# A change to a kernel

A Trainium2 kernel in Tile for eight cores. Each change is traced through the code before it is run; then its result is given, and at the end why.

## The inputs

From the reference program:

~~~python
kernel_name = 'mk_adj_resnorm_d2_adj_512_d5411a'
~~~

The reference program's inputs, by name, type and shape, before any split over the cores:

~~~text
x: bfloat16 [4096, 512]
adj: bfloat16 [4096, 4096]
L0_gnn_Wq: bfloat16 [512, 512]
L0_gnn_bq: bfloat16 [512]
L0_gnn_Wk: bfloat16 [512, 512]
L0_gnn_bk: bfloat16 [512]
L0_gnn_Wv: bfloat16 [512, 512]
L0_gnn_bv: bfloat16 [512]
L1_gnn_W1: bfloat16 [512, 128]
L1_gnn_b1: bfloat16 [128]
L1_gnn_W2: bfloat16 [128, 512]
L1_gnn_b2: bfloat16 [512]
~~~

## The kernel

This version passes the check below.

~~~python
from concourse import mybir
import concourse.bass as bass
from concourse.masks import make_identity
from concourse.dve_ops import TENSOR_ADD_SAT
from concourse.libnrt import PhysicalAddress, get_dma_mask_from_physical, logical_to_physical_core_id
BF = mybir.dt.bfloat16
F32 = mybir.dt.float32
I32 = mybir.dt.int32
ALU = mybir.AluOpType
AF = mybir.ActivationFunctionType
ENG = mybir.EngineType
CORES = ("core_a", "core_b", "hbm")
GROUPS = [list(range(8))]
EPS = 1e-5
HALF_SCALE = 0.5 / 512 ** 0.5
LAG = 10
NM = 32 - LAG
WARM = 6
NS = 30
CLAMP = 35.0
SUM_LO, SUM_HI = 1e-20, 1e30
PARTIES = [(0, (1, 2)), (0, (4, 5, 6)), (0, (3, 7)),
           (1, (0, 1, 2)), (1, (4, 5, 6)), (1, (3, 7)),
           (2, (0, 1, 2)), (2, (4, 5, 6)), (2, (3, 7)),
           (3, (0, 1, 2, 3, 4, 5, 6)), (3, (7,))]
def party(v, rank):
    k = [u == v and rank in ranks for u, ranks in PARTIES].index(True)
    return k if k < 4 else 4 + k
def input_shard_spec():
    return {"adj": (CORES, None), "L0_gnn_Wk": (None, CORES)}
def kernel(tc, ins, outs):
    nc = tc.nc
    x, adj = ins["x"], ins["adj"]
    out = outs[0]
    with tc.sbuf_pool(name="keep", bufs=1) as keep, tc.psum_pool(name="ps", bufs=8) as ps:
        def bank(shape, dt, name):
            return ps.tile(shape, dt, name=name, tag="bank")
        stage_cm = tc.sbuf_pool(name="stage", bufs=1)
        stage = stage_cm.__enter__()
        wq = keep.tile([128, 4, 512], BF, name="wq", tag="a")
        wk = stage.tile([128, 4, 64], BF, name="wk")
        xo = stage.tile([128, 4, 512], BF, name="xo")
        xs = stage.tile([128, 512], BF, name="xs")
        xq = stage.tile([128, 3, 4, 128], BF, name="xq")
        bq = stage.tile([128, 4], BF, name="bq")
        nc.scalar.dma_start(out=bq[:], in_=ins["L0_gnn_bq"][:].rearrange("(p k) -> p k", k=4))
        pid = nc.scalar.partition_id()
        def x_tiles(p):
            half = nc.s_assert_within(p >> 2, 0, 1)
            quarter = nc.s_assert_within(p & 3, 0, 3)
            v = x[:, :].rearrange("(s q p u) d -> q u p s d", s=4, q=2, u=4)
            return v[bass.ds(half, 1), bass.ds(quarter, 1)].rearrange("q u p s d -> p (q u s) d")
        nc.scalar.dma_start(out=xs[:], in_=x_tiles(pid)[:, 0, :])
        nc.scalar.dma_start(out=xo[:], in_=x[bass.ds(pid * 512, 512), :].rearrange("(p v) d -> p v d", v=4))
        eps = keep.tile([128, 1], F32, name="eps")
        nc.vector.memset(eps[:], EPS)
        e0 = stage.tile([128, 1], F32, name="e0")
        nc.scalar.activation(e0[:], eps[:], AF.Exp)
        nc.sync.dma_start(out=wk[:], in_=ins["L0_gnn_Wk"][:, :].rearrange("(p k) d -> p k d", k=4))
        for k in (0, 2):
            nc.sync.dma_start(out=wq[:, k:k + 2, :], in_=ins["L0_gnn_Wq"][:, :].rearrange("(p k) d -> p k d", k=4)[:, k:k + 2, :])
        ident = keep.tile([128, 128], BF, name="ident")
        make_identity(nc, ident[:])
        ones = keep.tile([128, 128], BF, name="ones")
        nc.vector.memset(ones[:], 1.0)
        warm = stage.tile([128, 512], BF, name="warm", tag="bv_r")
        nc.vector.memset(warm[:], 0.0)
        warm_ps = bank([128, 512], F32, "warm_ps")
        for _ in range(WARM):
            nc.tensor.matmul(warm_ps[:], lhsT=warm[:, 0:128], rhs=warm[:], start=True, stop=True)
        XT = keep.tile([128, 32, 512], BF, name="XT", tag="xt")
        xn = keep.tile([128, 32, 512], BF, name="xn")
        adjT = keep.tile([128, 32, 512], BF, name="adjT")
        PT = keep.tile([128, 32, 512], BF, name="PT")
        acc = keep.tile([128, 2, 512], F32, name="acc")
        nc.gpsimd.memset(acc[:], 0.0)
        qT = keep.tile([128, 4, 512], BF, name="qT")
        xoT = stage.tile([128, 4, 512], BF, name="xoT", tag="c")
        wvt = keep.tile([128, 4, 512], BF, name="wvt")
        w1 = keep.tile([128, 4, 128], BF, name="w1")
        w2 = keep.tile([128, 512], BF, name="w2")
        b1b = keep.tile([128, 128], BF, name="b1b")
        b2b = keep.tile([128, 512], BF, name="b2b")
        xb = keep.tile([128, 4, 512], F32, name="xb")
        sums = keep.tile([128, 4], F32, name="sums")
        rcp = keep.tile([128, 4], F32, name="rcp")
        ob = [keep.tile([128, 4, 128], BF, name=f"ob{v}") for v in range(4)]
        def load_quads(name, src, c0, as_=None):
            if as_ is None:
                as_ = stage.tile([128, 16, 128], BF, name=name, tag="as", bufs=3)
            for a in range(4):
                c1 = c0 + 128 * a
                nc.sync.dma_start(out=as_[32 * a:32 * a + 32],
                                  in_=src[:, c1:c1 + 128].rearrange("(b c) f -> c b f", c=32))
            return as_
        def load_adj(r, as_=None):
            return load_quads(f"as{r}", adj, 512 * r, as_)
        def xcols(t, d):
            return xn[:, t, :].rearrange("p (q u) -> p u q", u=4)[:, d, :]
        def load_xn(r, lo=0, hi=4):
            nc.sync.dma_start(out=xn[:, 4 * r + lo:4 * r + hi, :],
                              in_=x[512 * r:512 * r + 512, :].rearrange("(p v) d -> p v d", v=4)[:, lo:hi, :])
        def spread(dst, u, as_):
            nc.vector.transpose(out=dst.rearrange("p (b c) -> p b c", c=32),
                                in_=as_[:].rearrange("p b (q u) -> p b u q", u=4)[:, :, u, :])
        sends = {}
        def transpose_tile(s, tp=None):
            xm = stage.tile([128, 512], BF, name=f"xm{s}", tag="xm", bufs=2)
            if s == 0:
                for m in range(4):
                    nc.tensor.transpose(tp[:, m, :], xs[:].rearrange("p (q m) -> p m q", m=4)[:, m, :], ident[:])
                nc.scalar.copy(xm[:], tp[:].rearrange("p m q -> p (m q)"))
            else:
                nc.vector.transpose(out=xm[:].rearrange("p (u b c) -> p u b c", u=4, c=32),
                                    in_=xq[:, s - 1].rearrange("p b (q u) -> p u b q", u=4))
            sends[s] = xm
        def send_tile(cc, s):
            inc = cc.remote_dma_broadcast_einops(XT[:, 8 * s:8 * s + 8, :], sends[s][:], remote_sem=cc.sems[s],
                                                 repeat="R p f -> S p R f")
            cc.wait_inc(cc.sems[s], inc, acquire=[XT[:, 8 * s:8 * s + 8, :]])
        def scores(t, name, sp=None, ms=range(4)):
            if sp is None:
                sp = bank([128, 512], F32, name)
            for m in ms:
                nc.tensor.matmul(sp[:], lhsT=XT[:, t, 128 * m:128 * m + 128], rhs=qT[:, m, :], start=(m == 0), stop=(m == 3))
            return sp
        def row_sums(tag):
            sm = bank([128, 4], F32, f"sum_ps{tag}")
            srcs = [acb[:, h, :] for h in range(2)] + [PT[:, t, :] for t in range(NS, 32)]
            for v in range(4):
                for k, a in enumerate(srcs):
                    nc.tensor.matmul(sm[:, v:v + 1], lhsT=a.rearrange("p (q v) -> p v q", v=4)[:, v, :], rhs=ones[:, 0:1],
                                     start=(k == 0), stop=(k == len(srcs) - 1))
            return sm
        ORDER = {ENG.PE, ENG.DVE, ENG.Activation, ENG.SP}
        ms = stage.tile([128, 8, 256], BF, name="ms", tag="b")
        mu = stage.tile([64, 8, 16], BF, name="mu")
        with tc.collective(replica_groups=GROUPS, sems=6, shared_outs=[XT[:], ms[:], mu[:]]) as cc, tc.manual_schedule(engines=ORDER):
            pid_sp = nc.sync.partition_id()
            table = stage.tile([64, 16], BF, name="table")
            nc.vector.reduce_max(table[:], ident[0:64, 0:64].rearrange("p (j u) -> p j u", u=4), axis=mybir.AxisListType.X)
            pick = stage.tile([64, 4], BF, name="pick")
            nc.vector.reduce_max(pick[:], ident[0:64, 0:64].rearrange("p (j u) -> p u j", u=4), axis=mybir.AxisListType.X)
            mine = stage.tile([128, 64, 4], BF, name="mine")
            mine_u = stage.tile([64, 16], BF, name="mine_u")
            mp = [bank([128, 64], F32, f"mp{d}") for d in range(4)]
            for k in range(4):
                for d in range(4):
                    nc.tensor.matmul(mp[d][:], lhsT=wq[:, k, 128 * d:128 * d + 128], rhs=wk[:, k, :],
                                     start=(k == 0), stop=(k == 3))
            up = bank([64, 1], F32, "up")
            for k in range(4):
                nc.tensor.matmul(up[:], lhsT=wk[:, k, :], rhs=bq[:, k:k + 1], start=(k == 0), stop=(k == 3))
            def evac(on_act, dst, src):
                if on_act:
                    nc.scalar.copy(dst, src)
                else:
                    nc.vector.tensor_copy(dst, src)
            for d in range(4):
                evac(d % 2, mine[:, :, d], mp[d][:])
            uc = stage.tile([64, 1], F32, name="uc")
            nc.vector.tensor_copy(uc[:], up[:])
            nc.vector.tensor_scalar(out=mine_u[:], in0=table[:], scalar1=uc[:], scalar2=0.0, op0=ALU.mult, op1=ALU.add)
            inc = cc.remote_dma_broadcast_einops(ms[:], mine[:].rearrange("p i d -> p (i d)"), remote_sem=cc.sems[4], repeat="R p f -> S p R f")
            cc.wait_inc(cc.sems[4], inc, acquire=[ms[:]])
            inc = cc.remote_dma_broadcast_einops(mu[:], mine_u[:], remote_sem=cc.sems[5], repeat="R p f -> S p R f")
            cc.wait_inc(cc.sems[5], inc, acquire=[mu[:]])
            transpose_tile(0, bank([128, 4, 128], BF, "xt_ps0"))
            send_tile(cc, 0)
            as0 = stage.tile([128, 16, 128], BF, name="as0", tag="as", bufs=3)
            nc.gpsimd.tensor_copy(as0[:, 0, 0:1], sends[0][:, 0:1])
            staged = {0: load_adj(0, as0)}
            xt = x_tiles(pid_sp)
            def load_xq(s):
                for a in range(4):
                    nc.sync.dma_start(out=xq[32 * a:32 * a + 32, s - 1],
                                      in_=xt[:, s, 128 * a:128 * a + 128].rearrange("(b c) f -> c b f", c=32))
            load_xq(1)
            load_xn(0, 0, 2)
            staged[1] = load_adj(1)
            load_xn(0, 2, 4)
            u_sb = keep.tile([128, 4], F32, name="u_sb")
            nc.tensor.matmul(warm_ps[:], lhsT=warm[:, 0:128], rhs=warm[:], start=True, stop=True)
            for d in range(4):
                tp = bank([128, 4, 128], BF, f"xot_ps{d}")
                for v in range(4):
                    nc.tensor.transpose(tp[:, v, :], xo[:, v, 128 * d:128 * d + 128], ident[:])
                evac(d % 2 == 0, xoT[:, d, :].rearrange("p (q v) -> p v q", v=4), tp[:])
            qps = [bank([128, 512], F32, f"qp{m}") for m in range(4)]
            def qmm(m, d):
                nc.tensor.matmul(qps[m][:], lhsT=ms[:].rearrange("p r (j m d) -> p m d (r j)", m=4, d=4)[:, m, d], rhs=xoT[:, d, :],
                                 start=(d == 0), stop=(d == 3))
            for d in range(2):
                for m in range(4):
                    qmm(m, d)
            u_ps = bank([128, 4], F32, "u_ps")
            nc.tensor.matmul(u_ps[:], lhsT=mu[:].rearrange("p r j -> p (r j)"), rhs=pick[:], start=True, stop=True)
            nc.vector.tensor_scalar(out=u_sb[:], in0=u_ps[:], scalar1=HALF_SCALE, scalar2=0.0, op0=ALU.mult, op1=ALU.add)
            for m in range(4):
                qmm(m, 2)
                qmm(m, 3)
                if m % 2:
                    nc.scalar.activation(qT[:, m, :], qps[m][:], AF.Identity, bias=u_sb[:, m:m + 1], scale=HALF_SCALE)
                else:
                    nc.vector.tensor_scalar(out=qT[:, m, :], in0=qps[m][:], scalar1=HALF_SCALE, scalar2=u_sb[:, m:m + 1],
                                            op0=ALU.mult, op1=ALU.add)
            OT = None
            done = 0
            for t in range(32):
                r, u = divmod(t, 4)
                if t == 0:
                    spread(adjT[:, 0, :], 0, staged[0])
                    spread(adjT[:, 1, :], 1, staged[0])
                    bvb = stage.tile([128, 512], BF, name="bvb", tag="bv_r")
                if u == 0:
                    if r:
                        load_xn(r)
                    if r in (1, 3):
                        load_xq(2 + r // 2)
                    if r + 2 < 8:
                        staged[r + 2] = load_adj(r + 2)
                    if r == 3:
                        nc.sync.dma_start(out=bvb[:], in_=ins["L0_gnn_bv"][:].partition_broadcast(128))
                        nc.sync.dma_start(out=b2b[:], in_=ins["L1_gnn_b2"][:].partition_broadcast(128))
                        nc.sync.dma_start(out=b1b[:], in_=ins["L1_gnn_b1"][:].partition_broadcast(128))
                    if r == 6:
                        wv = load_quads("wv", ins["L0_gnn_Wv"], 0)
                    if r == 4:
                        nc.sync.dma_start(out=w1[:], in_=ins["L1_gnn_W1"][:, :].rearrange("(k p) d -> p k d", p=128))
                        nc.sync.dma_start(out=w2[:], in_=ins["L1_gnn_W2"][:, :])
                if t == 0:
                    first = [scores(e, f"s{e}", None, range(3)) for e in range(2)]
                    for e in range(2):
                        scores(e, None, first[e], (3,))
                sp = first[t] if t < 2 else scores(t, f"s{t}")
                if u % 2 == 0:
                    T = stage.tile([128, 2, 512], F32, name=f"T{t}", tag="T", bufs=2)
                nc.vector.custom_op(TENSOR_ADD_SAT, out=T[:, u % 2, :], in0=sp[:], in1=adjT[:, t, :], s0=CLAMP, s1=-3e38)
                if t in (1, 9, 17):
                    transpose_tile(1 + t // 8)
                    send_tile(cc, 1 + t // 8)
                for t2 in () if t == 0 else (2, 3) if t == 1 else (t + 2,) if t < 30 else ():
                    spread(adjT[:, t2, :], t2 % 4, staged[t2 // 4])
                if t in (27, 28, 30, 31):
                    u2 = (27, 28, 30, 31).index(t)
                    spread(wvt[:, u2, :], u2, wv)
                if t >= 30:
                    nc.scalar.activation(PT[:, t, :], T[:, u % 2, :], AF.Exp, scale=2.0)
                elif u % 2:
                    nc.scalar.activation(PT[:, t - 1:t + 1, :], T[:], AF.Exp, scale=2.0)
                    if t == NS - 1:
                        acb = stage.tile([128, 2, 512], BF, name="acb", tag="b")
                    if t < NS:
                        nc.gpsimd.tensor_tensor(out=acb[:] if t == NS - 1 else acc[:], in0=acc[:],
                                                in1=PT[:, t - 1:t + 1, :], op=ALU.add)
                if t == 18:
                    for v in range(4):
                        nc.gpsimd.tensor_tensor(out=xb[:, v, :], in0=xo[:, v, :], in1=bvb[:], op=ALU.add)
                if OT is None and t >= 5:
                    OT = [bank([128, 512], F32, f"OT{d}") for d in range(4)]
                if t >= 5:
                    target = min(NM, (2, 2, 4)[t - 5] if t < 8 else 4 + (t - 7) * (NM - 4) // 22)
                    while done < target:
                        for d in range(4):
                            nc.tensor.matmul(OT[d][:], lhsT=xcols(done, d), rhs=PT[:, done, :],
                                             start=(done == 0), stop=(done == NM - 1))
                        done += 1
                if done == NM and t == 29:
                    ots = keep.tile([128, 4, 512], F32, name="ots", tag="a")
                    for d in range(4):
                        if d % 2:
                            nc.vector.tensor_copy(ots[:, d, :], OT[d][:])
                        else:
                            nc.scalar.copy(ots[:, d, :], OT[d][:])
            assert done == NM, done
        def lag_bank(v):
            return bank([128, 4, 128], F32, f"lag{v}")
        def late_av(lp, v, d_range=range(4), t_range=range(NM, 32)):
            for d in d_range:
                for t in t_range:
                    nc.tensor.matmul(lp[:, d, :], lhsT=xcols(t, d),
                                     rhs=PT[:, t, :].rearrange("p (q v) -> p v q", v=4)[:, v, :],
                                     start=(t == NM), stop=(t == 31))
        def join(v, lp):
            nc.vector.tensor_tensor(out=ob[v][:], in0=lp[:], in1=ots[:].rearrange("p d (q v) -> p d v q", v=4)[:, :, v, :],
                                    op=ALU.add)
        with tc.manual_schedule(engines={ENG.PE}):
            lps = [lag_bank(v) for v in range(4)]
            for ts in (range(NM, 30), range(30, 32)):
                for v in range(4):
                    late_av(lps[v], v, (0,), ts)
            sm = row_sums("a")
            nc.vector.tensor_copy(sums[:], sm[:])
            ok = keep.tile([128, 4], BF, name="ok")
            ok2 = keep.tile([128, 4], BF, name="ok2")
            nc.vector.tensor_scalar(out=ok[:], in0=sums[:], scalar1=SUM_LO, scalar2=1.0, op0=ALU.is_ge, op1=ALU.mult)
            nc.vector.scalar_tensor_tensor(out=ok2[:], in0=sums[:], scalar=SUM_HI, in1=ok[:], op0=ALU.is_le, op1=ALU.mult)
            late_av(lps[0], 0, (1, 2, 3))
            join(0, lps[0])
            okp = bank([1, 1], F32, "ok_ps")
            for v in range(4):
                nc.tensor.matmul(okp[:], lhsT=ok2[:, v:v + 1], rhs=ones[:, 0:1], start=(v == 0), stop=(v == 3))
            flag = keep.tile([1, 1], I32, name="flag")
            nc.vector.tensor_scalar(out=flag[:], in0=okp[:], scalar1=511.5, scalar2=1.0, op0=ALU.is_lt, op1=ALU.mult)
            late_av(lps[1], 1, (1, 2, 3))
        bad = nc.values_load(flag[0:1, 0:1], engines=[ENG.PE, ENG.DVE, ENG.Activation, ENG.Pool, ENG.SP], min_val=0, max_val=1)
        with tc.If(bad > 0):
            rm = stage.tile([128, 2, 512], F32, name="rm", tag="T", bufs=2)
            R, mB = rm[:, 0, :], rm[:, 1, :]
            tmp2 = stage.tile([128, 2, 512], F32, name="tmp", tag="T", bufs=2)
            tmp, identf, mk = tmp2[:, 0, :], tmp2[:, 1, 0:128], tmp2[:, 1, 128:129]
            dg = stage.tile([128, 128], BF, name="dg", tag="bv_r")
            def at(tile, t):
                return tile[:, bass.ds(t, 1), :].rearrange("p o q -> p (o q)")
            def shifted(t, name):
                sp = bank([128, 512], F32, name)
                for m in range(4):
                    nc.tensor.matmul(sp[:], lhsT=at(XT, t)[:, 128 * m:128 * m + 128], rhs=qT[:, m, :],
                                     start=(m == 0), stop=(m == 3))
                nc.vector.tensor_tensor(out=tmp, in0=sp[:], in1=at(adjT, t), op=ALU.add)
            nc.vector.tensor_copy(identf, ident[:])
            nc.vector.memset(R, -3e38)
            with tc.For_i(0, 32, 1) as t:
                shifted(t, "f")
                nc.vector.tensor_tensor(out=R, in0=R, in1=tmp, op=ALU.max)
            with tc.For_i(0, 512, 128) as k:
                rp = bank([128, 128], F32, "rp")
                nc.vector.tensor_copy(tmp[:, 0:128], R[:, bass.ds(k, 128)])
                nc.tensor.transpose(rp[:], tmp[:, 0:128], identf)
                nc.vector.reduce_max(mk, rp[:], axis=mybir.AxisListType.X)
                nc.vector.tensor_scalar(out=dg[:], in0=ident[:], scalar1=mk, scalar2=0.0, op0=ALU.mult, op1=ALU.add)
                bpk = bank([128, 128], F32, "bpk")
                nc.tensor.matmul(bpk[:], lhsT=ones[:], rhs=dg[:], start=True, stop=True)
                nc.vector.tensor_copy(mB[:, bass.ds(k, 128)], bpk[:])
            nc.gpsimd.memset(acc[:], 0.0)
            nc.vector.memset(ots[:], 0.0)
            with tc.For_i(0, 32, 1) as t:
                shifted(t, "g")
                nc.vector.tensor_tensor(out=tmp, in0=tmp, in1=mB, op=ALU.subtract)
                nc.scalar.activation(at(PT, t), tmp, AF.Exp, scale=2.0)
                nc.gpsimd.tensor_tensor(out=acc[:, 0, :], in0=acc[:, 0, :], in1=at(PT, t), op=ALU.add)
                for d in range(4):
                    fo = bank([128, 512], F32, f"fo{d}")
                    nc.tensor.matmul(fo[:], lhsT=at(xn, t).rearrange("p (q u) -> p u q", u=4)[:, d, :], rhs=at(PT, t), start=True, stop=True)
                    nc.vector.tensor_tensor(out=ots[:, d, :], in0=ots[:, d, :], in1=fo[:], op=ALU.add)
            nc.vector.tensor_copy(acb[:, 0, :], acc[:, 0, :])
            sm2 = bank([128, 4], F32, "sum_psb")
            for v in range(4):
                nc.tensor.matmul(sm2[:, v:v + 1], lhsT=acb[:, 0, :].rearrange("p (q v) -> p v q", v=4)[:, v, :],
                                 rhs=ones[:, 0:1], start=True, stop=True)
            nc.vector.tensor_copy(sums[:], sm2[:])
            nc.vector.tensor_copy(ob[0][:], ots[:].rearrange("p d (q v) -> p d v q", v=4)[:, :, 0, :])
            for v in range(1, 4):
                nc.vector.memset(lps[v][:], 0.0)
            nc.gpsimd.memset(PT[:, NM:32, :], 0.0)
        nc.vector.reciprocal(rcp[:], sums[:])
        join(1, lps[1])
        stage_cm.__exit__(None, None, None)
        with tc.sbuf_pool(name="late", bufs=1) as late:
            Y = [late.tile([128, 8, 128], BF, name=f"Y{v}") for v in range(4)]
            H = [late.tile([128, 8, 128], BF, name=f"H{v}") for v in range(4)]
            fin_all = keep.tile([128, 4, 8, 512], BF, name="fin", tag="xt")
            fin = [fin_all[:, v] for v in range(4)]
            x1b = [late.tile([128, 512], BF, name=f"x1b{v}") for v in range(4)]
            def stats(z, name, n=2):
                st = late.tile([128, 6], F32, name=f"st{name}", tag="st", bufs=2)
                mv = late.tile([128, 2], F32, name=f"mv{name}", tag=f"mv{name[0]}", bufs=n)
                rstd = late.tile([128, 1], F32, name=f"rs{name}", tag=f"rs{name[0]}", bufs=n)
                nc.vector.bn_stats(out=st[:], in_=z[:])
                nc.vector.bn_aggr(out=mv[:], in_=st[:])
                nc.scalar.activation(rstd[:], mv[:, 1:2], AF.Abs_reciprocal_sqrt, bias=eps[:])
                return mv, rstd
            def project(v):
                wp = bank([128, 512], F32, f"wp{v}")
                for d in range(4):
                    nc.tensor.matmul(wp[:], lhsT=ob[v][:, d, :], rhs=wvt[:, d, :], start=(d == 0), stop=(d == 3))
                return wp
            with tc.collective(replica_groups=GROUPS, sems=15,
                               shared_outs=[t[:] for t in Y + H] + [fin_all[:]]) as cc:
                x1 = [None] * 4
                x1T = [None] * 4
                z, mvs, rstds = [None] * 4, [None] * 4, [None] * 4
                def first_z(v, wp):
                    z[v] = late.tile([128, 512], F32, name=f"z{v}")
                    nc.vector.scalar_tensor_tensor(out=z[v][:], in0=wp[:], scalar=rcp[:, v:v + 1], in1=xb[:, v, :],
                                                   op0=ALU.mult, op1=ALU.add)
                def first_stats(v):
                    mvs[v], rstds[v] = stats(z[v], f"a{v}", 4)
                def first_norm(v):
                    x1[v] = late.tile([128, 512], BF, name=f"x1_{v}", tag="x1", bufs=2)
                    nc.vector.tensor_scalar(out=x1[v][:], in0=z[v][:], scalar1=mvs[v][:, 0:1], scalar2=rstds[v][:],
                                            op0=ALU.subtract, op1=ALU.mult)
                def add_b2(v):
                    nc.vector.tensor_scalar(out=z[v][:], in0=z[v][:], scalar1=mvs[v][:, 0:1], scalar2=rstds[v][:],
                                            op0=ALU.subtract, op1=ALU.mult)
                    nc.vector.tensor_tensor(out=x1b[v][:], in0=z[v][:], in1=b2b[:], op=ALU.add)
                def turn(v):
                    tp = bank([128, 4, 128], BF, f"x1t_ps{v}")
                    for k in range(4):
                        nc.tensor.transpose(tp[:, k, :], x1[v][:, 128 * k:128 * k + 128], ident[:])
                    x1T[v] = late.tile([128, 4, 128], BF, name=f"x1T{v}", tag="x1T", bufs=2)
                    nc.scalar.copy(x1T[v][:], tp[:])
                def send_y(v):
                    yp = bank([128, 128], F32, f"yp{v}")
                    for k in range(4):
                        nc.tensor.matmul(yp[:], lhsT=x1T[v][:, k, :], rhs=w1[:, k, :], start=(k == 0), stop=(k == 3))
                    yb = late.tile([128, 128], BF, name=f"yb{v}")
                    nc.scalar.copy(yb[:], yp[:])
                    inc = cc.remote_dma_broadcast_einops(Y[v][:], yb[:], remote_sem=cc.sems[v], repeat="R p f -> S p R f")
                    cc.wait_inc(cc.sems[v], inc, acquire=[Y[v][:]])
                order = tc.manual_schedule(engines={ENG.PE, ENG.DVE, ENG.Activation})
                order.__enter__()
                first_z(0, project(0))
                first_stats(0)
                late_av(lps[2], 2, (1, 2, 3))
                first_norm(0)
                join(2, lps[2])
                wp1 = project(1)
                turn(0)
                first_z(1, wp1)
                late_av(lps[3], 3, (1, 2))
                send_y(0)
                first_stats(1)
                first_norm(1)
                late_av(lps[3], 3, (3,))
                join(3, lps[3])
                wp2 = project(2)
                turn(1)
                wp3 = project(3)
                send_y(1)
                first_z(2, wp2)
                first_stats(2)
                first_z(3, wp3)
                first_norm(2)
                adjv = adjT[:].rearrange("p t (q v) -> p t v q", v=4)
                hp = [bank([128, 128], F32, f"hp{v}") for v in range(4)]
                def pass1(u, v):
                    if u == 0:
                        nc.tensor.matmul(hp[v][:], lhsT=ident[:], rhs=b1b[:], start=True, stop=False)
                    for r in range(8):
                        nc.tensor.matmul(hp[v][:], lhsT=adjv[:, 4 * r + u, v, :], rhs=Y[u][:, r, :],
                                         start=False, stop=(u == 3 and r == 7))
                    if u == 3:
                        hb = late.tile([128, 128], BF, name=f"hb{v}")
                        nc.scalar.activation(hb[:], hp[v][:], AF.Relu)
                        return cc.remote_dma_broadcast_einops(H[v][:], hb[:], remote_sem=cc.sems[4 + v],
                                                              repeat="R p f -> S p R f")
                for v in range(3):
                    pass1(0, v)
                turn(2)
                first_stats(3)
                first_norm(3)
                pass1(0, 3)
                pass1(1, 0)
                send_y(2)
                turn(3)
                pass1(1, 1)
                pass1(1, 2)
                send_y(3)
                for v in range(4):
                    add_b2(v)
                for u, vs in ((1, (3,)), (2, range(3)), (3, range(3)), (2, (3,)), (3, (3,))):
                    for v in vs:
                        inc = pass1(u, v)
                for v in range(4):
                    cc.wait_inc(cc.sems[4 + v], inc, acquire=[H[v][:]])
                order.__exit__(None, None, None)
                order = tc.manual_schedule(engines={ENG.PE})
                order.__enter__()
                outv = out[:, :].rearrange("(r p v) d -> v p r d", p=128, v=4)
                res = [fin[v][:, 0, :] for v in range(4)]
                op, gp, gb = [None] * 4, [None] * 4, [None] * 4
                def residual(v):
                    op[v] = bank([128, 512], F32, f"op{v}")
                    nc.tensor.matmul(op[v][:], lhsT=ident[:], rhs=x1b[v][:], start=True, stop=False)
                def pass2(u, v, rs=range(8)):
                    if u == 0 and rs[0] == 0:
                        gp[v] = bank([128, 128], F32, f"gp{v}")
                    for r in rs:
                        nc.tensor.matmul(gp[v][:], lhsT=H[u][:, r, :], rhs=adjv[:, 4 * r + u, v, :],
                                         start=(u == 0 and r == 0), stop=(u == 3 and r == 7))
                    if u == 3:
                        gb[v] = late.tile([128, 128], BF, name=f"gb{v}", tag="gb", bufs=2)
                        nc.scalar.copy(gb[v][:], gp[v][:])
                def project2(v):
                    nc.tensor.matmul(op[v][:], lhsT=gb[v][:], rhs=w2[:], start=False, stop=True)
                def finish(v):
                    mv, rstd = stats(op[v], f"b{v}")
                    nc.vector.tensor_scalar(out=res[v], in0=op[v][:], scalar1=mv[:, 0:1], scalar2=rstd[:],
                                            op0=ALU.subtract, op1=ALU.mult)
                    for arm in tc.SwitchCoreId([ENG.Pool, ENG.Activation, ENG.SP], n=128):
                        rank = arm.logical % 8
                        if rank == 0:
                            if v == 0:
                                nc.scalar.dma_start(out=outv[v][:, 0, :], in_=res[v])
                            continue
                        root = int(logical_to_physical_core_id(arm.logical - rank))
                        pa = PhysicalAddress.from_phys(root)
                        cc.remote_dma(fin[v][:, rank, :], res[v], remote_sem=cc.sems[party(v, rank)], pid=pa.pnc,
                                      routing_id=pa.rid,
                                      dma_engine_mask=get_dma_mask_from_physical(int(arm.pa.phys), root))
                for u, v, rs in ((0, 0, range(8)), (0, 1, range(4)), (1, 0, range(8)), (0, 1, range(4, 6)),
                                 (2, 0, range(8)), (3, 0, range(8))):
                    pass2(u, v, rs)
                for v in range(4):
                    residual(v)
                    if v == 0:
                        pass2(0, 1, range(6, 8))
                        pass2(1, 1, range(2))
                    elif v < 3:
                        pass2(0, v + 1, range(4))
                    project2(v)
                    finish(v)
                    if v < 3:
                        for u in range(4):
                            if v or u:
                                pass2(u, v + 1, range((4 if v else 2) if u == (0 if v else 1) else 0, 8))
                order.__exit__(None, None, None)
                for arm in tc.SwitchCoreId([ENG.Pool, ENG.SP], n=128):
                    if arm.logical % 8:
                        continue
                    base = arm.logical
                    root = int(arm.pa.phys)
                    n = {k: bin(get_dma_mask_from_physical(int(logical_to_physical_core_id(base + k)), root)).count("1")
                         for k in range(1, 8)}
                    for v, ranks in PARTIES:
                        a, b = ranks[0], ranks[-1] + 1
                        step = ranks[1] - a if len(ranks) > 1 else 1
                        cc.wait_inc(cc.sems[party(v, a)], sum(n[k] for k in ranks if k),
                                    acquire=[fin[v][:, max(a, 1):b:step, :]])
                        nc.sync.dma_start(out=outv[v][:, a:b:step, :], in_=fin[v][:, a:b:step, :])
~~~

## The check

Each version is built for the chip and then run in the instruction-level simulator with its race detector on. The run must end, and the outputs must be finite and agree with the reference within bounds. A version can fail by a data race, a semaphore race, a deadlock, NaN or inf, wrong values, a read of memory that it has not written, or a refusal by the build. The simulator fills memory that was never written with NaN and refuses most reads of bytes that still belong to an earlier tile. Tile gives a tile its slot at its first write; tiles of one tag take their slots in the order in which the code first writes them, while other ready work may be reordered; a deadlock over slots is found when the kernel is built. The race detector takes semaphore waits and drains, with what follows from them, as order. Queue order serves between TensorE's matmuls and transposes, except in the row-tile case below; on another engine it does not order a compute instruction's write after an earlier compute instruction's read, whatever the distance. It also counts as data races, when nothing orders them, two engines on one PSUM bank and 32-partition quadrant, reads included; two matmuls from different row tiles of one tiling mode into one bank and quadrant; and two Pool instructions in which different Q7 cores both read or both write the same 16 partitions, the cores being counted from each operand's start partition. A wait on an engine's compute instruction covers its earlier compute instructions. Most reads of SBUF or PSUM bytes last written under another tensor's name are refused, padding included.

## Change 1, to the kernel above

~~~diff
--- before.py
+++ after.py
@@ -22,7 +22,7 @@
 PARTIES = [(0, (1, 2)), (0, (4, 5, 6)), (0, (3, 7)),
            (1, (0, 1, 2)), (1, (4, 5, 6)), (1, (3, 7)),
            (2, (0, 1, 2)), (2, (4, 5, 6)), (2, (3, 7)),
-           (3, (0, 1, 2, 3, 4, 5, 6)), (3, (7,))]
+           (3, (0, 1, 2)), (3, (4, 5, 6)), (3, (3, 7))]
 def party(v, rank):
     k = [u == v and rank in ranks for u, ranks in PARTIES].index(True)
     return k if k < 4 else 4 + k
@@ -62,7 +62,7 @@
         ident = keep.tile([128, 128], BF, name="ident")
         make_identity(nc, ident[:])
         ones = keep.tile([128, 128], BF, name="ones")
-        nc.vector.memset(ones[:], 1.0)
+        nc.gpsimd.memset(ones[:], 1.0)
         warm = stage.tile([128, 512], BF, name="warm", tag="bv_r")
         nc.vector.memset(warm[:], 0.0)
         warm_ps = bank([128, 512], F32, "warm_ps")
@@ -73,7 +73,8 @@
         adjT = keep.tile([128, 32, 512], BF, name="adjT")
         PT = keep.tile([128, 32, 512], BF, name="PT")
         acc = keep.tile([128, 2, 512], F32, name="acc")
-        nc.gpsimd.memset(acc[:], 0.0)
+        for h in range(2):
+            nc.gpsimd.memset(acc[:, h, :], 0.0)
         qT = keep.tile([128, 4, 512], BF, name="qT")
         xoT = stage.tile([128, 4, 512], BF, name="xoT", tag="c")
         wvt = keep.tile([128, 4, 512], BF, name="wvt")
@@ -284,6 +285,12 @@
         def join(v, lp):
             nc.vector.tensor_tensor(out=ob[v][:], in0=lp[:], in1=ots[:].rearrange("p d (q v) -> p d v q", v=4)[:, :, v, :],
                                     op=ALU.add)
+        def project(v, wp=None):
+            if wp is None:
+                wp = bank([128, 512], F32, f"wp{v}")
+            for d in range(4):
+                nc.tensor.matmul(wp[:], lhsT=ob[v][:, d, :], rhs=wvt[:, d, :], start=(d == 0), stop=(d == 3))
+            return wp
         with tc.manual_schedule(engines={ENG.PE}):
             lps = [lag_bank(v) for v in range(4)]
             for ts in (range(NM, 30), range(30, 32)):
@@ -303,6 +310,7 @@
             flag = keep.tile([1, 1], I32, name="flag")
             nc.vector.tensor_scalar(out=flag[:], in0=okp[:], scalar1=511.5, scalar2=1.0, op0=ALU.is_lt, op1=ALU.mult)
             late_av(lps[1], 1, (1, 2, 3))
+            wp0 = project(0)
         bad = nc.values_load(flag[0:1, 0:1], engines=[ENG.PE, ENG.DVE, ENG.Activation, ENG.Pool, ENG.SP], min_val=0, max_val=1)
         with tc.If(bad > 0):
             rm = stage.tile([128, 2, 512], F32, name="rm", tag="T", bufs=2)
@@ -339,8 +347,9 @@
                 nc.vector.tensor_tensor(out=tmp, in0=tmp, in1=mB, op=ALU.subtract)
                 nc.scalar.activation(at(PT, t), tmp, AF.Exp, scale=2.0)
                 nc.gpsimd.tensor_tensor(out=acc[:, 0, :], in0=acc[:, 0, :], in1=at(PT, t), op=ALU.add)
+                fos = [bank([128, 512], F32, f"fo{d}") for d in range(2)]
                 for d in range(4):
-                    fo = bank([128, 512], F32, f"fo{d}")
+                    fo = fos[d % 2]
                     nc.tensor.matmul(fo[:], lhsT=at(xn, t).rearrange("p (q u) -> p u q", u=4)[:, d, :], rhs=at(PT, t), start=True, stop=True)
                     nc.vector.tensor_tensor(out=ots[:, d, :], in0=ots[:, d, :], in1=fo[:], op=ALU.add)
             nc.vector.tensor_copy(acb[:, 0, :], acc[:, 0, :])
@@ -350,6 +359,7 @@
                                  rhs=ones[:, 0:1], start=True, stop=True)
             nc.vector.tensor_copy(sums[:], sm2[:])
             nc.vector.tensor_copy(ob[0][:], ots[:].rearrange("p d (q v) -> p d v q", v=4)[:, :, 0, :])
+            project(0, wp0)
             for v in range(1, 4):
                 nc.vector.memset(lps[v][:], 0.0)
             nc.gpsimd.memset(PT[:, NM:32, :], 0.0)
@@ -370,12 +380,7 @@
                 nc.vector.bn_aggr(out=mv[:], in_=st[:])
                 nc.scalar.activation(rstd[:], mv[:, 1:2], AF.Abs_reciprocal_sqrt, bias=eps[:])
                 return mv, rstd
-            def project(v):
-                wp = bank([128, 512], F32, f"wp{v}")
-                for d in range(4):
-                    nc.tensor.matmul(wp[:], lhsT=ob[v][:, d, :], rhs=wvt[:, d, :], start=(d == 0), stop=(d == 3))
-                return wp
-            with tc.collective(replica_groups=GROUPS, sems=15,
+            with tc.collective(replica_groups=GROUPS, sems=16,
                                shared_outs=[t[:] for t in Y + H] + [fin_all[:]]) as cc:
                 x1 = [None] * 4
                 x1T = [None] * 4
@@ -410,7 +415,7 @@
                     cc.wait_inc(cc.sems[v], inc, acquire=[Y[v][:]])
                 order = tc.manual_schedule(engines={ENG.PE, ENG.DVE, ENG.Activation})
                 order.__enter__()
-                first_z(0, project(0))
+                first_z(0, wp0)
                 first_stats(0)
                 late_av(lps[2], 2, (1, 2, 3))
                 first_norm(0)
@@ -453,8 +458,8 @@
                 pass1(0, 3)
                 pass1(1, 0)
                 send_y(2)
+                pass1(1, 1)
                 turn(3)
-                pass1(1, 1)
                 pass1(1, 2)
                 send_y(3)
                 for v in range(4):
~~~

### Trace

1. The hunks, in order.
 - PARTIES: the two entries for v=3 become three, the same rank split as for v=1 and v=2; touches `party`, the final semaphore indices and the store strides.
 - `ones` memset moves from Vector to Pool; SBUF `ones`, 128x128 BF.
 - `acc` memset splits into two Pool memsets of `acc[:, h, :]`.
 - `project` moves ahead of the first manual PE block and takes an optional `wp`.
 - `wp0 = project(0)` goes at the end of that block; one PSUM bank of tag "bank" (bufs=8).
 - In the If: `fos` holds two banks per trip instead of four `fo` tiles.
 - In the If: `project(0, wp0)` rewrites wp0.
 - The old `project` is removed; sems goes from 15 to 16.
 - `first_z(0, wp0)` replaces `first_z(0, project(0))`.
 - `pass1(1, 1)` now precedes `turn(3)`.

2. Semaphore indices. `party` gives k for k<4, else 4+k. PARTIES now has 12 entries, k=0..11: indices 0..3, then 8..15. The highest is 15, and sems=16 covers it. Before, 11 entries reached index 14 with sems=15. Sems 0..3 are shared with the Y broadcasts and 4..7 serve H, as before. On the root, k=0..3 now belong to the same parties as before: v=0 (three) and v=1 (0,1,2). No new sharing arises.

3. Are the v=3 waits and stores right? Entry (3,(0,1,2)): a=0, b=3, step=1, wait sum n[1]+n[2], acquire `fin[3][:, 1:3:1]`, store `0:3`. Slot 0 is `res[3]`, local and written by `finish(3)`. Entry (4,5,6): a=4, b=7, step 1. Entry (3,7): a=3, b=8, step=4, slots 3 and 7. The union is 0..7, each once. For v=3, rank 0 takes `continue`, and `if v == 0` writes slot 0 only for v=0. For v=0 the first entry is (1,2), so slot 0 is stored once. For v=3 entry 0 includes 0. `party(3, a)` with a=0, 4, 3 finds k=9, 10, 11, indices 13, 14, 15. Senders with ranks 1,2 use 13; 4,5,6 use 14; 3,7 use 15. Counts and senders agree.

4. `ones` on Pool. A memset of bf16 SBUF on Pool is legal. Who reads it? `row_sums` and the ok matmul on TensorE, and `bpk` and `sm2` in the If, all much later; Tile tracks the RAW dependency and emits the wait. Pool is not in ORDER's manual engines. `make_identity` precedes on Pool perhaps; different tensor. Closes.

5. `acc` halves. Memsets of [128,512] F32 on Pool touch disjoint bytes. The reader is the `tensor_tensor` on Pool over `acc[:]`, each core on its own 16 partitions with start partition 0, and Tile tracks it against both memsets. Two Pool memsets each write partitions 16k with core k; same core. Closes.

6. Where does `project(0)` in the PE block get operands? `ob[0]` is written by `join(0, lps[0])`, emitted earlier in the block; `wvt` is filled by `spread(wvt[:, u2, :], ...)` at t=27,28,30,31, all before. `project` refers to `ob`, `wvt` and `bank`, all defined. lhsT is `ob[0][:, d, :]` [128,128], rhs [128,512], output one bank. Legal.

7. PSUM slots. Eight slots, first-write order. At the end of the main loop OT[0..3] are live until the t=29 copies. Then lps 0..3 take four, `sm` a fifth, `okp` a sixth, `wp0` a seventh. lps[0] is last read by `join(0)`. lps[1..3] remain live through the If, since it memsets them and later code reads them. wp0 remains live also. Do the tiles before these release? `sp` tiles s0..s31 are read by the saturating add, OT by the copies, warm_ps and others earlier. All precede.

8. Inside the If, live at entry from outside: lps[1], lps[2], lps[3], wp0: four banks. `sm`, `okp`, lps[0] are done, since `flag` is read before and their readers are traced before. So four slots are free. Before the change three were held and five free, which fits four `fo` banks plus one `g`. Now four free: first loop "f": 1. Second loop: `rp`, `bpk`: 2. Third loop: `g`, fo0, fo1: 3. `sm2`: 1. Within four. That explains `fos`.

9. Does a reuse of `fos[d % 2]` hold? d=0: matmul start/stop into fo0, vector add reads it. d=2: matmul writes fo0 again; WAR on the same tile is tracked, and the matmul waits for the Vector add. `start=True` with a single matmul overwrites, so stale bits do not matter; no group is open across. Name "fo0" is used once per traced body. `fos` are made before `shifted`'s sp? No: `shifted(t, "g")` comes first in the body, and slots come at first write: g, fo0, fo1. fo1 waits for none. Closes.

10. `project(0, wp0)` inside the If. `ob[0]` is rewritten by Vector just before with `nc.vector.tensor_copy(ob[0][:], ...)`; that write is WAR against the earlier project(0) matmuls on PE, tracked. The matmul into wp0 starts with d=0 start=True, clearing the bank's bits over all four quadrants, and reaccumulates. The reader `first_z(0, wp0)` follows the If. On the untaken path wp0 holds the first projection. Scaling: `first_z` multiplies by rcp computed after the If. Unnormalised `ob[0]` is bf16; unchanged. If the check's inputs do not trip `bad`, the branch is skipped at run time, though built.

 The memset `nc.vector.memset(lps[v][:], 0.0)` for v=1: lps[1] already had late_av; for v=2,3 d=0 only; after the If `late_av(lps[2], 2, (1,2,3))` uses start at t==NM and PT zeros. Unchanged.

 lps holds four d column groups in one bank. For lps[2], d=0 group stops before d=1 starts with first_mm; column 0 data stays. Unchanged.

11. Could a non-finite wp0 arise on the untaken path? When `bad`=0, all sums are in [1e-20,1e30], so inputs are finite. If taken, the first projection could overflow but is overwritten, and `start=True` does not add. Inputs from `setup_float32` appear ordinary. Closes.

12. Slots after the If. Live: lps[1], lps[2], lps[3], wp0; old wp0 came after `join(1)`; now earlier. `first_z(0)` reads wp0 first. Then wp1, x1t_ps0, yp0: lps[2], lps[3] live plus these: 5. wp2, x1t_ps1, wp3, yp1: fine. No cycle: every release depends on earlier-ordered Vector or Scalar work. hp0..3 then take four; wp2, wp3 freed by first_z(2), first_z(3), traced before. Fits.

13. The swap: `pass1(1, 1)` before `turn(3)`. Order is PE manual: send_y(2), pass1(1,1), turn(3), pass1(1,2), send_y(3). pass1(1,1) reads Y[1]. Does Y[1]'s arrival depend on anything later? Each core sends Y[1] in `send_y(1)`, earlier on every core, and pass1(1,0) already waits for Y[1]. hp[1] was opened at pass1(0,1). No added wait. ACT order: send_y(2)'s copy, turn(3)'s copy, send_y(3)'s copy; no pass1 u=1 work on ACT. x1T bufs=2: x1T3 takes x1T1's slot, read by send_y(1). x1[3] bufs=2 takes x1[1]'s slot, read by turn(1). Closes.

14. Row tiles and bank conflicts: wp0's bank is its own; Tile gives no shared banks. First_z on Vector reads wp0 after PE completion by a tracked wait. Within the If, Vector memsets of lps and PE project are on different banks.

15. Does the move of wp0 across the If upset the `manual_schedule`? The block wraps project in PE order after late_av(lps[1]); `project(0)` needs join(0) on Vector, which needs late_av(lps[0]), earlier on PE; flag computation comes between on Vector with okp, whose matmul precedes project. No cycle.

 Is `wvt` complete at t=31? `spread` at t=30,31 on Vector precede. Fine.

16. Weighing. No fault found. The riskiest new access is the If's PSUM budget with wp0 live: four held plus at most g, fo0, fo1 fits eight, closed by `fo = fos[d % 2]`. Second is index 15, closed by `sems=16`. Unseen remains how the builder limits semaphores per collective. The forecast is a pass.

Verdict before the run: it passes the check (chance of passing: 87 in 100).

### Result

The version passed the check.

## Why change 1 passed

A near version deadlocked:

~~~text
concourse.bass_interp.DeadlockException: Deadlock detected!
Tile g_964 (needed by I-952, BassTileLoopBlock from kernel.py::345) is waiting for a slot of tag 'bank' of pool 'ps' (bufs=8); only 4 of that tag's slots are held (by lag1_752, lag2_753, lag3_754, wp0_885), but this control-flow block can't start until as many are free as its body uses.
If the tiles on a line above must be live at the same time, raise bufs= for their tag or give some of them another tag.
Core 0, ins I-985, InstTensorCopy from kernel.py::354 deadlocked waiting for instruction I-972, InstTensorTensor from kernel.py::349 to complete in instruction I-985
[cut]
~~~

From that version to this one:

~~~diff
--- before.py
+++ after.py
@@ -348,6 +348,7 @@
                 nc.scalar.activation(at(PT, t), tmp, AF.Exp, scale=2.0)
                 nc.gpsimd.tensor_tensor(out=acc[:, 0, :], in0=acc[:, 0, :], in1=at(PT, t), op=ALU.add)
+                fos = [bank([128, 512], F32, f"fo{d}") for d in range(2)]
                 for d in range(4):
-                    fo = bank([128, 512], F32, f"fo{d}")
+                    fo = fos[d % 2]
                     nc.tensor.matmul(fo[:], lhsT=at(xn, t).rearrange("p (q u) -> p u q", u=4)[:, d, :], rhs=at(PT, t), start=True, stop=True)
                     nc.vector.tensor_tensor(out=ots[:, d, :], in0=ots[:, d, :], in1=fo[:], op=ALU.add)
@@ -378,5 +379,5 @@
                 nc.vector.bn_stats(out=st[:], in_=z[:])
                 nc.vector.bn_aggr(out=mv[:], in_=st[:])
-                nc.vector.tensor_scalar(out=rstd[:], in0=mv[:, 1:2], scalar1=EPS, scalar2=-0.5, op0=ALU.add, op1=ALU.pow)
+                nc.scalar.activation(rstd[:], mv[:, 1:2], AF.Abs_reciprocal_sqrt, bias=eps[:])
                 return mv, rstd
             with tc.collective(replica_groups=GROUPS, sems=16,
~~~

The place most likely to break was the PSUM budget of the third loop in `tc.If(bad > 0)`. `wp0 = project(0)` keeps one more bank live across that block, beside lps[1], lps[2] and lps[3]. Of eight slots of tag "bank", four remain.

The loop body writes the `shifted(t, "g")` tile and the `fo` tiles. With `fo = bank([128, 512], F32, f"fo{d}")` inside `for d in range(4)`, the near version has five tiles there. Its message says four slots are held, by lag1, lag2, lag3 and wp0, and that the block "can't start until as many are free as its body uses". Five against four free cannot be met, so the build stops at tile g.

The passing version makes two tiles, `fos = [bank(...) for d in range(2)]`, and reuses them with `fo = fos[d % 2]`. The body then uses three. Each reuse is a tracked write after the Vector add's read, and each matmul has `start=True`, so nothing accumulates across d.

The near version also computes `rstd` on Vector with `ALU.pow`; the message does not point there.

The deciding rule, that this loop block can't start until as many slots are free as its body uses, comes from the message.

On a chip. No chip run of this version is shown, and a pass in the simulator leaves that open.

The trace in hindsight. The forecast was right. Steps 8 and 9 decided it: four banks held, three used by the body.

Step 9 says "fos are made before `shifted`'s sp? No", which is true: `shifted(t, "g")` precedes `fos` in the body.

Step 12 says "x1t_ps0, yp0: lps[2], lps[3] live plus these: 5". Recounted, lps[2], lps[3], wp1, x1t_ps0 and yp0 are five at most, so this holds.

Step 2's highest index 15 and step 3's three stores of slots 0 to 7 hold on recount.

Step 8 treated the sum as per loop, without the block rule; the message supplies it, and the sum stays right. Step 16's doubt about a limit on semaphores is settled: the build took `sems=16`.

Step 11's "so inputs are finite" does not follow: `flag` tests only the row sums, which are formed after the scores pass `TENSOR_ADD_SAT`. The slot count does not rest on it.

To carry over. When a change keeps one more tile live across a Tile control-flow block that does not use it, add the tiles that block's body uses to the others held from outside, and compare the sum with the tag's `bufs`.
